# A change to a kernel

A Trainium2 kernel in raw Bass. Each change is traced through the code before it is run; then its result is given, and at the end why.

## The inputs

From the reference program:

~~~python
kernel_name = 'mk_flamingo_gated_d1_seqx_r4_28e059'
~~~

The reference program's inputs, by name, type and shape:

~~~text
x: float32 [16, 256, 512]
ctx_2048: float32 [16, 256, 512]
g_xattn: float32 [1]
g_ffn: float32 [1]
L0_xattn_time_decay: float32 [512]
L0_xattn_time_first: float32 [512]
L0_ffn_router: float32 [512, 8]
L0_ffn_w_up_gate: float32 [8, 512, 704]
L0_ffn_w_down: float32 [8, 352, 512]
L0_ffn_shared_w_up_gate: float32 [512, 2816]
L0_ffn_shared_w_down: float32 [1408, 512]
~~~

## The kernel

This version passes the check below. Parts that the changes do not touch are left out, as marked.

~~~python
from collections import namedtuple
from contextlib import ExitStack
import concourse.bass as bass
from concourse import mybir
F32, F16, U32 = mybir.dt.float32, mybir.dt.float16, mybir.dt.uint32
ALU, ACT, AX = mybir.AluOpType, mybir.ActivationFunctionType, mybir.AxisListType
P = 128
BATCH, STEPS, D = 16, 256, 512
KT = D // P
TILES = BATCH * STEPS // P
UNITS = BATCH
UT = STEPS // P
UN = UT * P
GT = 4
GROUPS = TILES // GT
NTOK = TILES * P
SEG = P + 1
E, TOPK, I, J = 8, 2, 352, 1408
CAP = -(-(NTOK * TOPK * 5) // (E * 4))
ET = CAP // P
CH = 256
EC = CAP // CH
IT = -(-I // P)
IM = [min(P, I - P * m) for m in range(IT)]
JT = J // P
EPS = 1e-5
WS = 2.0 ** 7
HS = 2.0 ** 4
TRASH = E * CAP
WCH = 2 * KT + IT
NPOS = NTOK * TOPK // P + E - 1
START = [max(0, NPOS - ET * (E - e)) for e in range(E)]
HOMES = 3
STAGED = 8
LOAD_AHEAD = 4
SECOND = 5
TABLE_AT = 9
SECOND_AT = {2: [0], 3: [1, 2], 4: [3], 5: [4], 6: [5, 6], 7: [7], 8: [8, 9], 9: [10]}
EARLY = 2
EARLY_SLOTS = [(v, m) for v in (12, 13, 14) for m in (0, 5, 7, 10)][:WCH]
EARLY_AT = {slot: q for q, slot in enumerate(EARLY_SLOTS)}
EARLY_LOAD_AT = {((v, m + 1) if m + 1 < JT else (v + 1, 0)): q + 2 for q, (v, m) in enumerate(EARLY_SLOTS) if q + 2 < WCH}
SMALL = 9728
TABS = 6
PSTEPS = 8
PMADE = 10
CMADE = 6 + 6 + 4 + E - 1
HELD = 3
FIRST_HELD = UNITS - HELD
HTILES = HELD * UT
SP_N = 3
LOOP = (1, 6)
STAGE_AT = {
    "stats_x": (-21, -16),
    "norm_k": (-19, -13),
    "turn_k": (-18, -12),
    "factors": (-16, -10),
    "turn_v": (-16, -10),
    "den": (-14, -9),
    "num": (-13, -8),
    "divide": (-12, -7),
    "turn_y": (-11, -6),
    "add_y": (-10, -5),
    "norm_x2": (-9, -4),
    "split_x": (-8, -3),
    "logits": (-6, -1),
    "choose": (-6, 1),
}
UP_HI_AT = {(-2, 5): [0], (-2, 7): [1], (-2, 8): [2], (-2, 10): [3], (-1, 1): [4], (-1, 4): [5], (-1, 5): [6],
            (-1, 6): [7], (-1, 9): [8], (-1, 10): [9], (0, 1): [10]}
UP_LO_AT = {(-2, 7): [0], (-2, 9): [1], (-1, 2): [2], (-1, 4): [3], (-1, 5): [4], (-1, 9): [5], (-1, 10): [6],
            (0, 0): [7], (0, 2): [8], (0, 4): [9], (0, 5): [10]}
DN_HI_AT = {(0, 5): [0], (0, 6): [1], (0, 7): [2], (0, 9): [3], (0, 10): [4, 5], (1, 0): [6], (1, 1): [7],
            (1, 3): [8], (1, 5): [9], (1, 6): [10]}
DN_LO_AT = {(0, 7): [0], (0, 8): [1], (0, 9): [2], (0, 10): [3], (1, 0): [4, 5], (1, 2): [6, 7], (1, 4): [8],
            (1, 5): [9], (1, 7): [10]}
W_LOAD_AT = {(-2, 6): [4, 5], (-2, 9): [6, 7], (-1, 1): [8], (-1, 2): [9, 10]}
D_LOAD_AT = {(0, 3): range(0, 4), (0, 4): range(4, 8), (0, 5): range(8, JT)}
class Unit(namedtuple("Unit", "n i")):
    @property
    def v(self):
        return 2 * self.n + self.i
    @property
    def par(self):
        return self.i % 2
    @property
    def half(self):
        return self.n + self.i // 2
    @property
    def fixed(self):
        return isinstance(self.n, int)
    def shift(self, d):
        return Unit(self.n, self.i + d)
    def exists(self):
        return not self.fixed or 0 <= self.v < UNITS
    def tile(self, k):
        return UT * self.v + k
class Route(namedtuple("Route", "i base c0 nt at")):
    @property
    def pre(self):
        return self.nt + 2
    @property
    def end(self):
        return self.base + self.pre + 8
def group_route(g):
    return Route(g, 14 * g, GT * g, GT, 0)
LAST = [Route(GROUPS - 1, 14 * (GROUPS - 1), TILES - GT, UT, 0), Route(GROUPS, 14 * (GROUPS - 1) + 12, TILES - UT, UT, UT)]
def tiles_at(stage, u, s):
    return [(u.shift(-(o // JT)), k) for k, o in enumerate(STAGE_AT[stage])
            if o % JT == s and u.shift(-(o // JT)).exists()]
def key(u, s):
    return (u.v, s) if u.fixed else None
def build(nc, x, ctx_in, g_x, g_f, t_decay, t_first, router, w_ug, w_dn, s_ug, s_dn, out):
    es = ExitStack()
    with es:
        def sb(name, shape, dt):
            return es.enter_context(nc.sbuf_tensor(name, shape, dt))
        def pb(name, shape):
            return es.enter_context(nc.psum_tensor(name, shape, F32))
        def sem(name):
            return es.enter_context(nc.semaphore(name))
        xhl_d = nc.dram_tensor("xhl_d", (NTOK, 2 * D), F16, kind="Internal").ap()
        moe_d = nc.dram_tensor("moe_d", (NTOK + 4 * P, D), F32, kind="Internal").ap()
        slot_d = nc.dram_tensor("slot_d", (TRASH + TOPK * NTOK, 2), F32, kind="Internal").ap()
        acc = sb("acc", [P, TILES * D], F32)
        wreg = sb("wreg", [P, JT * 3 * 1024], F16)
        HW = JT * 2 * UN
# ... lines 128 to 142 left out
        def carve(words):
            a = wkv[:, at[0]:at[0] + words]
            at[0] += words
            return a
        ctxb = [carve(D) for _ in range(2)]
        kbuf = carve(D)
        ek = carve(D)
# ... lines 150 to 156 left out
        UW = 2 * 2 * KT * I
        EW = UW + IT * 2 * D
# ... lines 159 to 175 left out
        def freed(words):
            a = acc[:, fr[0]:fr[0] + words]
            fr[0] += words
            return a
        gidx = freed(NPOS).bitcast(U32)
        didx = freed(NPOS).bitcast(U32)
        wslot = freed(NPOS)
        assert fr[0] <= FIRST_HELD * UT * D
        wst = [acc[:, 2 * EW // 2 + D * r:2 * EW // 2 + D * (r + 1)] for r in range(2)]
        assert 2 * EW // 2 + 2 * D <= SMALL
        fr[0] = SMALL
        def small(words, rows=E * ET):
            return freed(words)[0:rows]
# ... lines 189 to 253 left out
        PU = [pb(f"PU{r}", [P, 2 * UN]) for r in range(3)]
        PD = [pb(f"PD{r}", [P, 512]) for r in range(2)]
        PT = pb("PT", [P, 512])
        PR = pb("PR", [P, 512])
        PL = pb("PL", [P, 512])
# ... lines 259 to 261 left out
        exps = sem("exps"); consts = sem("consts"); rhi = sem("rhi"); rlo = sem("rlo")
        x_in = [[sem(f"x_in{p}{k}") for k in range(UT)] for p in range(2)]; v_in = [sem(f"v_in{r}") for r in range(2)]
        bn_done = [sem(f"bn{n}") for n in range(2)]; inv_done = [sem(f"inv{n}") for n in range(2)]
        k_norm = sem("k_norm"); k_turned = sem("k_turned"); v_turned = sem("v_turned"); v_used = sem("v_used")
        ek_ready = sem("ek_ready"); k2_ready = sem("k2_ready")
        d_used = sem("d_used"); scanned_d = sem("scanned_d"); summed_d = sem("summed_d"); nd_ready = sem("nd_ready")
# ... lines 268 to 288 left out
        def chunk_home(w):
            if w < WCH:
                return w % 2, 16 * (w // 2 + 1)
            if w < EARLY * WCH:
                n = w - WCH
                return 2 + n % SECOND, 16 * (n // SECOND + 1)
            n = w - EARLY * WCH
            return 2 + SECOND + n % STAGED, 16 * (n // STAGED + 1)
        def chunks_at(t):
            n, m = divmod(t - 1, ET)
            if not 0 <= n < E - EARLY:
                return []
            return [(n + EARLY, q) for q in range(WCH) if (q // 2 if q < 6 else q - 3) == m]
        ew_in = [sem(f"ew_in{r}") for r in range(2 + SECOND + STAGED)]
        ew_hi = sem("ew_hi"); ew_lo = sem("ew_lo")
# ... lines 304 to 309 left out
        def acc_tile(c):
            return acc[:, bass.ds(c * D, D)]
        block = es.enter_context(nc.Block())
        x_rows, ctx_rows, out_rows = (t.rearrange("b t d -> (b t) d") for t in (x, ctx_in, out))
        ug_v = s_ug.rearrange("(k p) (g m c) -> p g m k c", p=P, g=2, m=JT)
        dn_v = s_dn.rearrange("(j p) c -> p j c", p=P)
        MOE_PARTS = FIRST_HELD + 1
        EARLY_PARTS = 11
        up_set = [(PU[0], PU[1]), (PU[2], PL)]
        def ring_of(u, m):
            n = JT * u.v + m
            if m >= SP_N:
                return n - SP_N + 1
            if u.fixed and u.v == 0:
                return None
            return JT * (u.v - 1) + max(q for q in range(JT) if q % SP_N == m) + 1
        @block.sync
        def _(sp):
            def wait_alone(s, v):
                sp.wait_ge(s, v)
                sp.sem_inc(sp_waits, 1)
            def load_x(u, k):
                c = u.tile(k)
                sp.dma_start(acc_tile(c), x_rows[bass.ds(c * P, P), :]).then_inc(x_in[u.par][k], 16)
            def load_ctx(c, r):
                sp.dma_start(ctxb[r], ctx_rows[bass.ds(c * P, P), :]).then_inc(v_in[r], 16)
            def load_u(m):
                for g in range(2):
                    sp.dma_start(ust[m][:, g], ug_v[:, g, m]).then_inc(wu_in[m], 16)
            def load_d(j):
                sp.dma_start(dst[j], dn_v[:, j]).then_inc(wd_in[j], 16)
            def turn_and_store(u, k):
                c = u.tile(k)
                wait_alone(xlo_ready, c + 1)
                if not (u.fixed and u.v < 2):
                    wait_alone(up_ready, JT * (u.v - 1))
                sp.dma_start_transpose(
                    xT[:, u.par, :, :, k * P:(k + 1) * P].rearrange("p h k t -> p (h k) t"), x16[k]).then_inc(x_turned[k], 16)
                sp.dma_start(xhl_d[bass.ds(c * P, P), :], x16[k]).then_inc(xhl_stored[k], 16)
            def start_sums(u):
                wait_alone(down_added, UT * u.v + UT)
                sp.dma_start(moe_d[bass.ds(u.v * UN, UN), :].rearrange("(j p) d -> p j d", p=P),
                             acc[:, bass.ds(u.v * UT * D, UT * D)].rearrange("p (j d) -> p j d", j=UT)).then_inc(moe_started, 16)
            def load_chunk(e, q):
                w = WCH * e + q
                r = chunk_home(w)[0]
                if e == 0 and w >= 2:
# ... lines 357 to 361 left out
                if q < 2 * KT:
                    k, g = q // 2, q % 2
                    sp.dma_start(wst[r][:, 0:I], w_ug[e, k * P:(k + 1) * P, g * I:(g + 1) * I]).then_inc(ew_in[r], 16)
                else:
                    j = q - 2 * KT
                    sp.dma_start(wst[r][0:IM[j], :], w_dn[e, j * P:j * P + IM[j], :]).then_inc(ew_in[r], 16)
            def unit(u, first=0):
                for s in range(first, JT):
                    if s == 1 and not (u.fixed and not 2 <= u.v < FIRST_HELD + 2):
                        start_sums(u.shift(-2))
                    for v, k in tiles_at("turn_v", u, s):
                        if v.shift(1).exists():
                            wait_alone(v_turned, v.tile(k) + 1)
                            load_ctx(v.tile(k) + 2, k)
                    for m in W_LOAD_AT.get(key(u, s), ()):
                        load_u(m)
                    for v, k in tiles_at("split_x", u, s):
                        turn_and_store(v, k)
                        if v.shift(2).exists():
                            if u.fixed and u.v in (1, 2):
                                sp.wait_ge(wd_lo, 5 if u.v == 1 and k == 0 else 6 if u.v == 1 else JT)
                                sp.wait_ge(wu_lo, JT)
                            load_x(v.shift(2), k)
# ... lines 385 to 388 left out
                    if key(u, s) == (0, 7):
                        sp.wait_ge(pmade, PMADE)
                        sp.dma_start(moe_d[NTOK - HTILES * P:NTOK + 4 * P, :].rearrange("(p a) (b c) -> p (a b) c", p=P, c=P),
                                     zeros[:, :].unsqueeze(1).to_broadcast([P, (HTILES + 4) * KT, P])).then_inc(moe_started, 16)
            for k in range(UT):
                load_x(Unit(0, 0), k)
                load_ctx(k, k)
            load_u(0)
            for k in range(UT):
                load_x(Unit(0, 1), k)
            for m in range(1, 4):
# ... lines 400 to 412 left out
            def turn_slots(t):
                sp.wait_ge(gathered[t % 4], 16 * (t // 4 + 1))
                if t >= 4:
                    wait_alone(eup_ready, t - 3)
                sp.dma_start_transpose(xgT[:, t % 4].rearrange("p h k t -> p (h k) t"), xg[t % 4]).then_inc(xg_turned[t % 4], 16)
# ... lines 418 to 435 left out
            for lo in range(0, held, held // 2):
                sp.dma_start(out_rows[lo:lo + held // 2, :].rearrange("(p a) d -> p (a d)", p=P),
                             moe_d[lo:lo + held // 2, :].rearrange("(p a) d -> p (a d)", p=P)).then_inc(out_stored, 16)
            for c in range(FIRST_HELD * UT, TILES):
                sp.wait_ge(combined, HTILES)
                sp.wait_ge(down_added, c + 1)
# ... lines 442 to 448 left out
        def _(pool):
            made_n = [0]
            def chain(ins):
                made_n[0] += 1
                ins.then_inc(pmade, 1)
                pool.wait_ge(pmade, made_n[0])
# ... lines 455 to 474 left out
            def wait_alone(s, v):
                pool.wait_ge(s, v)
                pool.sem_inc(pool_waits, 1)
            def inv_std(n, c):
                wait_alone(bn_done[n], 2 * c + 2)
                if not (isinstance(c, int) and c == 0):
                    wait_alone((k_norm, xhi_ready)[n], c)
                pool.tensor_scalar(ve[:, n:n + 1], mv[:, n, 1:2], EPS, None, ALU.add).then_inc(inv_done[n], 1)
                pool.wait_ge(inv_done[n], 3 * c + 1)
                pool.tensor_tensor(rstd[:, n:n + 1], ve[:, n:n + 1], mhalf[:, :], ALU.pow).then_inc(inv_done[n], 1)
                wait_alone(inv_done[n], 3 * c + 2)
                pool.tensor_scalar(nmr[:, n:n + 1], mv[:, n, 0:1], rstd[:, n:n + 1], -1.0, ALU.mult,
                                   ALU.mult).then_inc(inv_done[n], 1)
# ... lines 488 to 501 left out
            def add_den(c):
                pool.wait_ge(d_used, c + 1)
                pool.wait_ge(scanned_d, c + 1)
                pool.tensor_tensor(nd[:, 1], nd[:, 1], scan_out[:, 1, :, 0:P], ALU.add).then_inc(summed_d, 1)
            def add_num(c):
                pool.wait_ge(scanned, c + 1)
                pool.tensor_tensor(nd[:, 0], nd[:, 0], scan_out[:, 0, :, 0:P], ALU.add).then_inc(summed, 1)
            def send_slots(r, t):
                if t == 0:
                    wait_alone(rsteps, r.end)
                for k in range(TOPK):
                    pool.indirect_dma_start(
                        out=slot_d, out_offset=bass.IndirectOffsetOnAxis(ap=sidx[:, 2 * (r.at + t) + k:2 * (r.at + t) + k + 1], axis=0),
                        in_=stw[:, k, r.at + t, :], in_offset=None).then_inc(slots_sent, 16)
            def split_up_lo(m):
                pool.wait_ge(wu_hi, m + 1)
                pool.tensor_tensor(sU[:, m, :, 1], ust[m], sU[:, m, :, 0], ALU.subtract).then_inc(wu_lo, 1)
            def split_down_lo(m):
                pool.wait_ge(wd_hi, m + 1)
                pool.tensor_tensor(sD[:, m, 1], dst[m], sD[:, m, 0], ALU.subtract).then_inc(wd_lo, 1)
            def hidden_lo(u, m):
                n = JT * u.v + m
                r = m % SP_N
                pool.wait_ge(hhi_ready, n + 1)
                pool.tensor_tensor(hh[:, u.par, m, 1, :], srng[:, r, :], hh[:, u.par, m, 0, :], ALU.subtract).then_inc(hlo_ready, 1)
            def unit(u, first=0):
                for s in range(first, JT):
# ... lines 529 to 532 left out
                    for v, k in tiles_at("factors", u, s):
                        factors(v.tile(k))
                    for v, k in tiles_at("den", u, s):
                        add_den(v.tile(k))
                    for v, k in tiles_at("num", u, s):
                        add_num(v.tile(k))
                    for v, k in tiles_at("add_y", u, s):
                        inv_std(1, v.tile(k))
# ... lines 541 to 546 left out
                    for v, k in tiles_at("stats_x", u, s):
                        inv_std(0, v.tile(k))
# ... lines 549 to 560 left out
            def keep(ins):
                tables[0] += 1
                ins.then_inc(cmade, 1)
                pool.wait_ge(cmade, tables[0])
            def count_from(out, base, pattern, lanes=0):
                keep(pool.iota(out, pattern=pattern, base=base, channel_multiplier=lanes, allow_small_or_imprecise_dtypes=True))
            def expert_tables():
                pool.wait_ge(moe_started, 16 * (EARLY_PARTS + 1))
                keep(pool.memset(sel, 1.0))
                keep(pool.affine_select(out=sel, in_=sel, compare_op=ALU.is_ge, fill=0.0, base=0,
                                        pattern=[[-ET, E]], channel_multiplier=1))
                keep(pool.affine_select(out=sel, in_=sel, compare_op=ALU.is_ge, fill=0.0, base=ET - 1,
                                        pattern=[[ET, E]], channel_multiplier=-1))
                count_from(own_tile[:, 0:E], 0, [[ET, E]], -1)
                count_from(own_tile[:, E:2 * E], 0, [[-ET, E]], 1)
                count_from(multiples, 0, [[P, ET]])
            def place_tables():
                count_from(places, 1, [[1, NPOS]])
                count_from(earliest, START[1] + 1 - ET, [[ET, E]])
                keep(pool.tensor_scalar(earliest, earliest, 1.0, None, ALU.max))
                count_from(home_row, 0, [[0, HOMES], [-1, HOMES], [0, ET]])
                count_from(landed, -16, [[16, (NPOS + 1) // 2], [0, 2]])
                count_from(spare_rows, 2 * P, [[0, (NPOS + 1) // 2], [P, 2]])
            def home_tables():
                count_from(lane, 0, [[1, P]])
                pool.memset(ones, 1.0).then_inc(cmade, 1)
                pool.memset(one, 1.0).then_inc(cmade, 1)
                tables[0] += 2
                keep(pool.memset(home_of, float((E - 1) % HOMES)))
                for e in range(E - 2, -1, -1):
                    keep(pool.affine_select(out=home_of, in_=home_of, compare_op=ALU.is_ge, fill=float(e % HOMES),
                                            base=-ET * (e + 1), pattern=[[0, 1]], channel_multiplier=1))
# ... lines 593 to 613 left out
            def gather_rows(t):
                if t >= 4:
                    pool.wait_ge(xg_turned[t % 4], 16 * (t // 4))
                pool.indirect_dma_start(
                    out=xg[t % 4], out_offset=None, in_=xhl_d,
                    in_offset=bass.IndirectOffsetOnAxis(ap=gidx[:, t:t + 1], axis=0)).then_inc(gathered[t % 4], 16)
            AHEAD = 7
            for t in range(AHEAD):
# ... lines 622 to 638 left out
        def _(act):
# ... lines 640 to 644 left out
            act.wait_ge(consts, 2)
            act.activation(decay[:, :, 1], PR[:, KT:2 * KT], ACT.Exp).then_inc(exps, 1)
            act.wait_ge(exps, 1)
            act.activation(decay[:, :, 2], decay[:, :, 1], ACT.Exp, scale=-1.0).then_inc(exps, 1)
            act.activation(e12[:, :, :], e12[:, :, :], ACT.Exp).then_inc(exps, 1)
            def wait_alone(s, v):
                act.wait_ge(s, v)
                act.sem_inc(act_waits, 1)
            def split_down_hi(m):
                act.wait_ge(wd_in[m], 16)
                act.activation(dst[m], dst[m], ACT.Copy, scale=WS).then_inc(wd_sc, 1)
                act.wait_ge(wd_sc, m + 1)
                act.activation(sD[:, m, 0], dst[m], ACT.Copy).then_inc(wd_hi, 1)
            def split_up_hi(m):
                act.wait_ge(wu_in[m], 32)
                act.activation(ust[m], ust[m], ACT.Copy, scale=WS).then_inc(wu_sc, 1)
                act.wait_ge(wu_sc, m + 1)
                act.activation(sU[:, m, :, 0], ust[m], ACT.Copy).then_inc(wu_hi, 1)
            def norm_k(c):
                if not (isinstance(c, int) and c == 0):
                    wait_alone(k_turned, c)
                wait_alone(inv_done[0], 3 * c + 3)
                act.activation(kbuf, acc_tile(c), ACT.Identity, bias=nmr[:, 0:1], scale=rstd[:, 0:1]).then_inc(k_norm, 1)
            def exp_k(c):
                act.wait_ge(k_turned, c + 1)
                if not (isinstance(c, int) and c == 0):
                    act.wait_ge(k2_ready, c)
                act.activation(ek, PT[:, :], ACT.Exp).then_inc(ek_ready, 1)
            def norm_x2(u, k):
                c = u.tile(k)
                if not (u.fixed and u.v == 0):
                    wait_alone(xlo_ready, c - 1)
                    wait_alone(xhl_stored[k], 16 * u.v)
                    wait_alone(x_turned[k], 16 * u.v)
                wait_alone(inv_done[1], 3 * c + 3)
                act.activation(xln[k], acc_tile(c), ACT.Identity, bias=nmr[:, 1:2], scale=rstd[:, 1:2]).then_inc(xln_ready, 1)
                act.activation(x16[k][:, 0:D], acc_tile(c), ACT.Identity, bias=nmr[:, 1:2],
                               scale=rstd[:, 1:2]).then_inc(xhi_ready, 1)
            def gate_factors():
                act.wait_ge(const_in, 16 * 3)
                act.activation(gates[:, 2:4], gates[:, 0:2], ACT.Tanh).then_inc(exps, 1)
                act.activation(rt_w[:, 0], rt_f[:, :, :], ACT.Copy, scale=WS).then_inc(rhi, 1)
            def exp_diff(r):
                act.wait_ge(diff_ready, r.i + 1)
                act.activation(wexp[:, 1, 0:r.nt], wexp[:, 0, 0:r.nt], ACT.Exp, scale=1.0 / WS).then_inc(wexp_ready, 1)
            def hidden_silu(u, m):
                n = JT * u.v + m
                r = m % SP_N
                act.wait_ge(up_ready, n + 1)
                free = ring_of(u, m)
                if free is not None:
                    act.wait_ge(hlo_ready, free)
                act.activation(srng[:, r, :], PU[r][:, 0:UN], ACT.Silu, scale=1.0 / WS).then_inc(silu_done, 1)
            def hidden_hi(u, m, buf):
                n = JT * u.v + m
                r = m % SP_N
                if m == 0:
# ... lines 702 to 705 left out
                    elif buf < 2:
                        act.wait_ge(down_ready, UT * (u.v - 1))
                    else:
                        act.wait_ge(wd_lo, JT)
# ... lines 710 to 712 left out
            def buf_of(u):
                return 2 if u.fixed and u.v == UNITS - 1 else u.par
            def unit(u, first=0, also=None):
                for s in range(first, JT):
                    for v, k in tiles_at("norm_x2", u, s):
                        norm_x2(v, k)
                    for v, k in tiles_at("norm_k", u, s):
                        norm_k(v.tile(k))
                    for v, k in tiles_at("turn_k", u, s):
                        exp_k(v.tile(k))
# ... lines 723 to 741 left out
            def weights_hi(e, q):
                r, n = chunk_home(WCH * e + q)
                act.wait_ge(ew_in[r], n)
                if q < 2 * KT:
                    act.activation(eU[e % HOMES][:, q % 2, 0, q // 2], wst[r][:, 0:I], ACT.Copy, scale=WS).then_inc(ew_hi, 1)
                else:
                    j = q - 2 * KT
                    act.activation(eD[e % HOMES][0:IM[j], j, 0], wst[r][0:IM[j], :], ACT.Copy, scale=WS).then_inc(ew_hi, 1)
            def early_hi(v, m):
                if (v, m) in EARLY_AT:
                    weights_hi(0, EARLY_AT[v, m])
# ... lines 753 to 760 left out
            def second_hi(m):
                for q in SECOND_AT.get(m, ()):
                    weights_hi(1, q)
            unit(Unit(0, UNITS - 1), 0, second_hi)
            hidden_hi(Unit(0, UNITS - 1), JT - 1, 2)
            def expert_silu(t):
                act.wait_ge(eup_ready, t + 1)
                if t >= 2:
                    act.wait_ge(eh_turned, t - 1)
                act.activation(eh[:, t % 2, 0:I], up_set[t % 2][0][:, 0:I], ACT.Silu, scale=1.0 / WS).then_inc(esilu_done, 1)
            def expert_hi(t):
                act.wait_ge(eh_turned, t + 1)
                act.activation(ehT[:, t % 2, 0, :], PR[:, 0:IT * P], ACT.Copy).then_inc(ehhi_ready, 1)
            def stage_out(t):
                act.wait_ge(edown_ready, t + 1)
                if t >= 3:
                    act.wait_ge(rows_added[(t - 3) % 2], 16 * (1 + (t - 3) // 2))
                act.activation(ostage[t % 3], PD[t % 2][:, :], ACT.Copy, scale=wslot[:, t:t + 1]).then_inc(ostaged, 1)
# ... lines 779 to 789 left out
        def _(pe):
            def turn(dst, src):
                for kt in range(KT):
                    mm = pe.transpose(dst[:, kt * P:(kt + 1) * P], src[:, kt * P:(kt + 1) * P], ident[:, :])
                return mm
            def turn_k(u, k):
                c = u.tile(k)
                pe.wait_ge(k_norm, c + 1)
                if not (u.fixed and u.v == 0):
                    pe.wait_ge(x2_done, c - 1)
                elif k == 1:
                    pe.wait_ge(ek_ready, 1)
                turn(PT, kbuf).then_inc(k_turned, 1)
            def turn_v(u, k):
                c = u.tile(k)
                if not (u.fixed and u.v == 0 and k == 0):
                    pe.wait_ge(v_used, c)
                else:
                    pe.wait_ge(exps, 3)
                pe.wait_ge(v_in[k], 16 * (u.v + 1))
                turn(PR, ctxb[k]).then_inc(v_turned, 1)
            def turn_y(u, k):
                c = u.tile(k)
                pe.wait_ge(y_done, c + 1)
                if u.fixed and u.v == UNITS - 1 and k == 1:
                    pe.wait_ge(x2_done, c)
                else:
                    pe.wait_ge(ek_ready, c + 2)
                turn(PT, nd[:, 0].rearrange("p k t -> p (k t)")).then_inc(y_turned, 1)
            def logits(u, k):
                c = u.tile(k)
                pe.wait_ge(x_turned[k], 16 * (u.v + 1))
                if isinstance(c, int) and c == 0:
                    pe.wait_ge(rlo, 1)
                else:
                    pe.wait_ge(logits_taken, c)
                if k == 1 and u.fixed and u.v == UNITS - 1:
                    pe.wait_ge(rsteps, LAST[0].base + LAST[0].pre + 1)
                elif k == 1 and u.par == 0 and not (u.fixed and u.v == 0):
                    r = group_route(u.half - 1)
                    pe.wait_ge(rsteps, r.base + r.pre + 1)
                for hl in range(2):
                    for kt in range(KT):
                        mm = pe.matmul(PL[:, 0:2 * E], xT[:, u.par, hl, kt, k * P:(k + 1) * P], rt_w[:, :, kt, :],
                                       start=(hl == 0 and kt == 0), stop=(hl == 1 and kt == KT - 1))
                mm.then_inc(logits_ready, 1)
            def positions(r, taken):
                pe.wait_ge(rsteps, r.base + r.pre)
                pe.wait_ge(logits_taken, taken)
                pe.matmul(PL[:, 0:r.nt * E], pref[:, 0, :], ohs[:, 0:r.nt, :], start=True, stop=False)
                pe.matmul(PL[:, 0:r.nt * E], pref[:, 1, :], ohx[:, 0:r.nt, :], start=False, stop=True).then_inc(pos_ready, 1)
            def up_pair(u, m, attend, attend_late):
                n = JT * u.v + m
                r = m % SP_N
                if m == 0:
                    for k in range(UT):
                        pe.wait_ge(x_turned[k], 16 * (u.v + 1))
                if u.fixed and u.v == 0:
# ... lines 848 to 863 left out
            def turn_table():
                pe.wait_ge(slots_back, 16)
                pe.wait_ge(v_used, TILES)
                pe.wait_ge(psteps, PSTEPS + 2)
                pe.matmul(PR[:, 0:NPOS], tokt[:, :, 0], Pm, start=True, stop=False)
                pe.matmul(PR[:, 0:NPOS], lane, spare, start=False, stop=False)
                pe.matmul(PR[:, 0:NPOS], ones, spare_at, start=False, stop=True).then_inc(slots_turned, 1)
                pe.matmul(PR[:, NPOS:2 * NPOS], tokt[:, :, 1], Pm, start=True, stop=True).then_inc(slots_turned, 1)
            def count_all():
                r = LAST[1]
                pe.wait_ge(rsteps, r.base + r.pre + 2)
                pe.matmul(PL[0:E * ET, 0:E], pref[:, 1, 0:E * ET], ohx[:, 0, :], start=True, stop=True).then_inc(counts_ready, 1)
            def place_homes():
                pe.wait_ge(psteps, PSTEPS)
                pe.matmul(PL[0:1, E:E + NPOS], home_of, Pm, start=True, stop=True).then_inc(homes_turned, 1)
                pe.matmul(PL[0:1, E + NPOS:E + 2 * NPOS], one, Pm, start=True, stop=True).then_inc(homes_turned, 1)
            def down_block(u, j):
                if u.fixed and u.v == 0:
                    pe.wait_ge(wd_lo, j + 1)
                elif j == 0:
                    pe.wait_ge(down_added, UT * u.v)
                pe.wait_ge(hlo_ready, JT * u.v + j + 1)
                for t in range(UT):
                    for a, b in ((0, 0), (0, 1), (1, 0)):
                        mm = pe.matmul(PD[t][:, :], hh[:, u.par, j, a, t * P:(t + 1) * P], sD[:, j, b, :],
                                       start=(j == 0 and a + b == 0), stop=(j == JT - 1 and a == 1))
                    if j == JT - 1:
                        mm.then_inc(down_ready, 1)
            def unit(u, first=0):
                for s in range(first, JT):
                    for v, k in tiles_at("turn_k", u, s):
                        turn_k(v, k)
                    def attend():
                        for v, k in tiles_at("turn_v", u, s):
                            turn_v(v, k)
                        for v, k in tiles_at("logits", u, s):
                            logits(v, k)
                        if u.fixed and u.v >= UNITS - 2:
                            if s == (7 if u.v == UNITS - 2 else 1):
                                positions(LAST[u.par], TILES - 1 + u.par)
                            if u.v == UNITS - 1 and s == 3:
                                count_all()
                            if u.v == UNITS - 1 and s == 5:
                                place_homes()
                        elif u.par == 1 and s == 8 and not (u.fixed and u.v < 0):
                            positions(group_route(u.half), UT * u.v + 3)
                    def attend_late():
                        for v, k in tiles_at("turn_y", u, s):
                            turn_y(v, k)
                    if u.fixed and u.v < 0:
                        attend()
                        attend_late()
                    else:
                        if u.fixed and u.v == UNITS - 1 and s == TABLE_AT:
                            turn_table()
                        up_pair(u, s, attend, attend_late)
# ... lines 920 to 924 left out
            pe.wait_ge(tab_in, 32)
            pe.transpose(PR[:, 0:2 * KT], tab_rows, ident[0:2 * KT, 0:2 * KT]).then_inc(tab_turned, 1)
            unit(Unit(0, -2), 1)
            for v in range(-1, 2):
# ... lines 929 to 934 left out
            def home_at(t):
                return pe.value_load(homes[0:1, t:t + 1], min_val=0, max_val=HOMES - 1)
            def weights(h, lo, rows, cols):
                return home[0:rows, bass.ds(h, 1), lo:lo + cols].rearrange("p n c -> p (n c)")
            def expert_up(t, h, between):
                for e in range(E):
# ... lines 941 to 956 left out
            def turn_hidden(t):
                pe.wait_ge(eh_ready, t + 1)
                if t > 0:
                    pe.wait_ge(ehlo_ready, t)
                for m in range(IT):
                    mm = pe.transpose(PR[:, m * P:(m + 1) * P], eh[:, t % 2, m * P:(m + 1) * P], ident[:, :])
                mm.then_inc(eh_turned, 1)
            def expert_down(t, h):
                pe.wait_ge(ehlo_ready, t + 1)
                if t >= 2:
                    pe.wait_ge(ostaged, t - 1)
                for m in range(IT):
                    M = IM[m]
                    for a, b in ((0, 0), (0, 1), (1, 0)):
                        mm = pe.matmul(PD[t % 2][:, :], ehT[0:M, t % 2, a, m * P:(m + 1) * P],
                                       weights(h, UW + (m * 2 + b) * D, M, D),
                                       start=(m == 0 and a + b == 0), stop=(m == IT - 1 and a == 1))
                mm.then_inc(edown_ready, 1)
            def held_down(u, t):
                PX = (PD, (PT, PR))[u % 2][t]
                if u == UNITS - 1:
                    pe.wait_ge(down_added, UT * (u - 2) + t + 1)
                buf = 2 if u == UNITS - 1 else u % 2
                pe.wait_ge(hlo_ready, JT * (u + 1))
                for j in range(JT):
                    for a, b in ((0, 0), (0, 1), (1, 0)):
                        mm = pe.matmul(PX[:, :], hh[:, buf, j, a, t * P:(t + 1) * P], sD[:, j, b, :],
                                       start=(j == 0 and a + b == 0), stop=(j == JT - 1 and a == 1))
                mm.then_inc(down_ready, 1)
            pe.wait_ge(x2_done, TILES)
            held_down(FIRST_HELD, 0)
            pe.wait_ge(gidx_ready, 3)
            pe.wait_ge(down_added, FIRST_HELD * UT)
            pe.wait_ge(homes_ready, 1)
            pe.wait_ge(h_ready, JT * UNITS)
# ... lines 992 to 1001 left out
            for u in range(FIRST_HELD + 1, UNITS):
                if u % 2 == 0:
                    pe.wait_ge(ostaged, NPOS)
                for t in range(UT):
                    held_down(u, t)
        @block.vector
        def _(dve):
            def wait_alone(s, v):
                dve.wait_ge(s, v)
                dve.sem_inc(dve_waits, 1)
            def decay_table():
                dve.wait_ge(exps, 2)
                dve.tensor_copy(decay[:, :, 3:SEG], decay[:, :, 2].unsqueeze(2).to_broadcast([P, KT, SEG - 3])).then_inc(tabs, 1)
                dve.tensor_copy(decay[:, :, 1], decay[:, :, 2]).then_inc(tabs, 1)
                dve.memset(decay[:, :, 0], 0.0).then_inc(tabs, 1)
                dve.memset(lt[:, :], 0.0).then_inc(tabs, 1)
                dve.memset(topv[:, :], 0.0).then_inc(tabs, 1)
                dve.wait_ge(tabs, TABS - 1)
            def gate_table():
                dve.wait_ge(exps, 4)
                dve.tensor_scalar(gates[:, 0:1], gates[:, 3:4], 1.0 / (WS * HS), None, ALU.mult).then_inc(tabs, 1)
                dve.wait_ge(rhi, 1)
                dve.scalar_tensor_tensor(out=rt_w[:, 1], in0=rt_f[:, :, :], scalar=WS, in1=rt_w[:, 0],
                                         op0=ALU.mult, op1=ALU.subtract).then_inc(rlo, 1)
                dve.wait_ge(tabs, TABS)
            dve.wait_ge(tab_turned, 1)
            dve.tensor_scalar(e12[:, 1, :], PR[:, 0:KT], 0.0, None, ALU.min).then_inc(consts, 1)
            dve.tensor_scalar(e12[:, 0, :], PR[:, 0:KT], 0.0, -1.0, ALU.max, ALU.mult).then_inc(consts, 1)
            def stats(c, n):
                if not (isinstance(c, int) and c == 0):
                    wait_alone(inv_done[n], 3 * c)
                dve.bn_stats(bn[:, n, :], acc_tile(c)).then_inc(bn_done[n], 1)
                wait_alone(bn_done[n], 2 * c + 1)
                dve.bn_aggr(mv[:, n, :], bn[:, n, :]).then_inc(bn_done[n], 1)
            def stats_x(u, k):
                wait_alone(x_in[u.par][k], 16 * (u.half + 1))
                stats(u.tile(k), 0)
            def den(u, k):
                c = u.tile(k)
                v = PR[:, :].rearrange("p (k t) -> p k t", k=KT)
                dve.wait_ge(k2_ready, c + 1)
                if k == 0:
                    dve.memset(scan_in[:, :, :, 0], 0.0).then_inc(carried, 1)
                    dve.memset(nd[:, 1, :, 0], 1.0).then_inc(nd_ready, 1)
                else:
                    dve.wait_ge(scanned, c)
                    dve.tensor_copy(scan_in[:, :, :, 0], scan_out[:, :, :, P]).then_inc(carried, 1)
                    dve.sem_inc(nd_ready, 1)
                dve.wait_ge(v_turned, c + 1)
                dve.wait_ge(nd_ready, c + 1)
                if not (u.fixed and u.v == 0 and k == 0):
                    dve.wait_ge(y_turned, c)
                dve.tensor_tensor(nd[:, 0], v, nd[:, 1], ALU.mult).then_inc(d_used, 1)
                dve.wait_ge(carried, c + 1)
                if not (u.fixed and u.v == 0 and k == 0):
                    dve.wait_ge(summed, c)
                dve.tensor_tensor_scan(scan_out[:, 1].rearrange("p k s -> p (k s)"), decay.rearrange("p k s -> p (k s)"),
                                       scan_in[:, 1].rearrange("p k s -> p (k s)"), 0.0, ALU.mult, ALU.add).then_inc(scanned_d, 1)
            def num(u, k):
                c = u.tile(k)
                v = PR[:, :].rearrange("p (k t) -> p k t", k=KT)
                dve.tensor_tensor(scan_in[:, 0, :, 1:SEG], v, scan_in[:, 1, :, 1:SEG], ALU.mult).then_inc(v_used, 1)
                dve.wait_ge(v_used, c + 1)
                dve.tensor_tensor_scan(scan_out[:, 0].rearrange("p k s -> p (k s)"), decay.rearrange("p k s -> p (k s)"),
                                       scan_in[:, 0].rearrange("p k s -> p (k s)"), 0.0, ALU.mult, ALU.add).then_inc(scanned, 1)
            def divide(c):
                wait_alone(summed_d, c + 1)
                dve.reciprocal(nd[:, 1], nd[:, 1]).then_inc(rcp_done, 1)
                dve.wait_ge(rcp_done, c + 1)
                dve.wait_ge(summed, c + 1)
                dve.tensor_tensor(nd[:, 0], nd[:, 0], nd[:, 1], ALU.mult).then_inc(y_done, 1)
            def add_y(c):
                dve.wait_ge(y_turned, c + 1)
                dve.scalar_tensor_tensor(out=acc_tile(c), in0=PT[:, :], scalar=gates[:, 2:3], in1=acc_tile(c),
                                         op0=ALU.mult, op1=ALU.add).then_inc(x2_done, 1)
                wait_alone(x2_done, c + 1)
                stats(c, 1)
            def split_x(u, k):
                c = u.tile(k)
                dve.wait_ge(xln_ready, c + 1)
                dve.wait_ge(xhi_ready, c + 1)
                dve.tensor_tensor(x16[k][:, D:2 * D], xln[k], x16[k][:, 0:D], ALU.subtract).then_inc(xlo_ready, 1)
            def choose_experts(c):
                dve.wait_ge(logits_ready, c + 1)
                dve.tensor_reduce(lt[:, :], PL[:, 0:2 * E].rearrange("p (n e) -> p e n", n=2), AX.X, ALU.add).then_inc(logits_taken, 1)
                wait_alone(logits_taken, c + 1)
                dve.max(top8[:, :], lt[:, :]).then_inc(top_steps, 1)
                wait_alone(top_steps, 4 * c + 1)
                dve.max_index(top8i[:, :], top8[:, :], lt[:, :]).then_inc(top_steps, 1)
                dve.wait_ge(top_steps, 4 * c + 2)
                dve.tensor_copy(topv[:, bass.ds(2 * c, 2)], top8[:, 0:2]).then_inc(top_steps, 1)
                dve.tensor_copy(topi[:, bass.ds(2 * c, 2)], top8i[:, 0:2]).then_inc(top_steps, 1)
            def hidden(u, m):
                n = JT * u.v + m
                r = m % SP_N
                dve.wait_ge(silu_done, n + 1)
                dve.scalar_tensor_tensor(out=srng[:, r, :], in0=PU[r][:, UN:2 * UN], scalar=HS / WS, in1=srng[:, r, :],
                                         op0=ALU.mult, op1=ALU.mult).then_inc(h_ready, 1)
            def hidden_lo(u, m, buf):
                n = JT * u.v + m
                r = m % SP_N
                dve.wait_ge(hlo_ready, n)
                dve.wait_ge(hhi_ready, n + 1)
                dve.tensor_tensor(hh[:, buf, m, 1, :], srng[:, r, :], hh[:, buf, m, 0, :], ALU.subtract).then_inc(hlo_ready, 1)
            def slot_indices():
                dve.wait_ge(slots_turned, 2)
                dve.wait_ge(moe_started, 16 * MOE_PARTS)
                dve.memset(eh[:, :, I:IT * P], 0.0)
                dve.tensor_scalar(gidx[:, :], PR[:, 0:NPOS], NTOK + 0.25, NTOK - 0.75, ALU.add, ALU.min).then_inc(gidx_ready, 1)
                dve.tensor_scalar(didx[:, :], PR[:, 0:NPOS], NTOK + 0.25, None, ALU.add).then_inc(gidx_ready, 1)
                dve.tensor_scalar(wslot[:, :], PR[:, NPOS:2 * NPOS], gates[:, 0:1], None, ALU.mult).then_inc(gidx_ready, 1)
            def pstep(n, ins):
                ins.then_inc(psteps, 1)
                wait_alone(psteps, n)
# ... lines 1116 to 1130 left out
            def place_drains():
                pstep(12, dve.tensor_tensor(begins, places[0:1].unsqueeze(2).to_broadcast([1, NPOS, E]),
                                           counts[0:1, 1 + E:1 + 2 * E].unsqueeze(1).to_broadcast([1, NPOS, E]), ALU.is_equal))
                pstep(13, dve.tensor_reduce(begin, begins, AX.X, ALU.max))
                dve.scalar_tensor_tensor(out=drains, in0=begin, scalar=16.0, in1=landed[:, 1:1 + NPOS],
                                         op0=ALU.mult, op1=ALU.add).then_inc(drains_ready, 1)
            def place_experts():
                dve.wait_ge(homes_turned, 2)
                pstep(9, dve.tensor_scalar(spare, PL[0:1, E + NPOS:E + 2 * NPOS], 1.0, -1.0, ALU.subtract, ALU.mult))
                pstep(10, dve.tensor_tensor(spare_at, spare, spare_rows[:, 0:NPOS], ALU.mult))
                pstep(11, dve.scalar_tensor_tensor(out=no_home, in0=PL[0:1, E + NPOS:E + 2 * NPOS], scalar=1.0, in1=no_home,
                                                  op0=ALU.subtract, op1=ALU.mult))
                dve.tensor_tensor(homes, PL[0:1, E:E + NPOS], no_home, ALU.add).then_inc(homes_ready, 1)
            def add_down(c, t, PX):
                dve.wait_ge(down_ready, c + 1)
                dve.scalar_tensor_tensor(out=acc_tile(c), in0=PX[t][:, :], scalar=gates[:, 0:1], in1=acc_tile(c),
                                         op0=ALU.mult, op1=ALU.add).then_inc(down_added, 1)
            def step(r, n, ins):
                ins.then_inc(rsteps, 1)
                wait_alone(rsteps, r.base + n)
            def tstep(r, n, ins):
                ins.then_inc(tr_steps, 1)
                wait_alone(tr_steps, 10 * r.i + n)
            def chosen(t, r):
                return t[:, bass.ds(2 * r.c0, 2 * r.nt)].rearrange("p (t n) -> p n t", n=2)
            def route_choices(r):
                wait_alone(top_steps, 4 * (r.c0 + r.nt))
                vg, tg, nt = chosen(topv, r), chosen(topi, r), r.nt
                dve.tensor_tensor(wexp[:, 0, 0:nt], vg[:, 1], vg[:, 0], ALU.subtract).then_inc(diff_ready, 1)
                for k in range(TOPK):
                    step(r, 1 + k, dve.tensor_tensor(oh[:, k, 0:nt], tg[:, k].unsqueeze(2).to_broadcast([P, nt, E]),
                                                     iotae[:, :].unsqueeze(1).to_broadcast([P, nt, E]), ALU.is_equal))
                step(r, 3, dve.tensor_tensor(ohs[:, 0:nt, :], oh[:, 0, 0:nt], oh[:, 1, 0:nt], ALU.add))
                for t in range(1, nt):
                    dve.tensor_tensor(ohx[:, t], ohx[:, t - 1], ohs[:, t - 1], ALU.add).then_inc(rsteps, 1)
                    dve.wait_ge(rsteps, r.base + 3 + t)
            def take_positions(r):
                nt, pre = r.nt, r.pre
                wait_alone(pos_ready, r.i + 1)
                step(r, pre + 1, dve.tensor_copy(pos[:, 0:nt, :], PL[:, 0:nt * E].rearrange("p (t e) -> p t e", e=E)))
                step(r, pre + 2, dve.tensor_tensor(ohx[:, 0], ohx[:, nt - 1], ohs[:, nt - 1], ALU.add))
            def count_slots(r):
                nt, pre = r.nt, r.pre
                for k in range(TOPK):
                    step(r, pre + 3 + k, dve.tensor_tensor(sprod[:, k, 0:nt], oh[:, k, 0:nt], pos[:, 0:nt, :], ALU.mult))
                step(r, pre + 5, dve.tensor_reduce(posk[:, :, 0:nt], sprod[:, :, 0:nt, :], AX.X, ALU.add))
                step(r, pre + 6, dve.tensor_scalar(valid[:, :, 0:nt], posk[:, :, 0:nt], float(CAP), None, ALU.is_lt))
                step(r, pre + 7, dve.scalar_tensor_tensor(out=slot[:, :, 0:nt], in0=chosen(topi, r), scalar=float(CAP),
                                                          in1=posk[:, :, 0:nt], op0=ALU.mult, op1=ALU.add))
            def address_slots(r):
                nt, pre, lo = r.nt, r.pre, r.at
                rows = rowid[:, bass.ds(r.c0, nt)]
                if not (isinstance(r.i, int) and r.i == 0):
                    wait_alone(slots_sent, 16 * TOPK * (r.c0 - lo))
                for k in range(TOPK):
# ... lines 1186 to 1196 left out
            def route_slots(r):
                take_positions(r)
                count_slots(r)
                address_slots(r)
            def unit(u, first=0, also=None):
                for s in range(first, JT):
                    if not (u.fixed and u.v < 0):
                        w = u if s > 0 else u.shift(-1)
                        if w.exists():
                            hidden(w, (s - 1) % JT)
                        if u.fixed and u.v == UNITS - 1 and s >= 2:
                            hidden_lo(u, s - 2, 2)
                    if s == 0 and not (u.fixed and not 2 <= u.v < FIRST_HELD + 2):
                        for t in range(UT):
                            add_down(UT * (u.v - 2) + t, t, PD)
                    for v, k in tiles_at("add_y", u, s):
                        add_y(v.tile(k))
                    for v, k in tiles_at("choose", u, s):
                        if k == 1 and not (u.fixed and u.v == UNITS - 1):
                            choose_experts(v.tile(k))
                    if u.fixed and u.v == UNITS - 1 and s == 0:
                        choose_experts(TILES - 1)
                    for v, k in tiles_at("stats_x", u, s):
                        stats_x(v, k)
                    for v, k in tiles_at("split_x", u, s):
                        split_x(v, k)
                    for v, k in tiles_at("divide", u, s):
                        divide(v.tile(k))
                    for v, k in tiles_at("den", u, s):
                        if v.fixed and v.v == 0 and k == 0:
                            decay_table()
                        den(v, k)
                    for v, k in tiles_at("num", u, s):
                        num(v, k)
                        if v.fixed and v.v == 0 and k == 0:
                            gate_table()
                    for v, k in tiles_at("choose", u, s):
                        if k == 0:
                            choose_experts(v.tile(k))
                    if u.fixed and u.v >= UNITS - 2:
                        if s == (5 if u.v == UNITS - 2 else 0):
                            route_choices(LAST[u.par])
                        if s == (8 if u.v == UNITS - 2 else 1):
                            route_slots(LAST[u.par])
                        if u.v == UNITS - 1 and s == 4:
                            place_tiles()
                        if u.v == UNITS - 1 and s == 10:
                            place_drains()
                        if u.v == UNITS - 1 and s == 6:
                            place_experts()
                        if u.v == UNITS - 1 and s == 9:
                            slot_indices()
                    elif u.par == 1 and not (u.fixed and u.v < 0):
                        if s == 7:
                            route_choices(group_route(u.half))
                        if s == 9:
                            take_positions(group_route(u.half))
                            if u.fixed and u.v == UNITS - 3:
# ... lines 1255 to 1269 left out
            def weights_lo(e, q):
# ... lines 1271 to 1273 left out
                if q < 2 * KT:
                    hi, lo = (eU[e % HOMES][:, q % 2, a, q // 2] for a in range(2))
                    dve.scalar_tensor_tensor(out=lo, in0=wst[r][:, 0:I], scalar=WS, in1=hi,
                                             op0=ALU.mult, op1=ALU.subtract).then_inc(ew_lo, 1)
                else:
                    j = q - 2 * KT
                    hi, lo = (eD[e % HOMES][0:IM[j], j, a] for a in range(2))
                    dve.scalar_tensor_tensor(out=lo, in0=wst[r][0:IM[j], :], scalar=WS, in1=hi,
                                             op0=ALU.mult, op1=ALU.subtract).then_inc(ew_lo, 1)
            def early_lo(v, m):
                if (v, m) in EARLY_AT:
                    weights_lo(0, EARLY_AT[v, m])
            for v in range(2 * LOOP[1], UNITS - 1):
                unit(Unit(0, v), 0, lambda m: early_lo(v, m))
            def second_lo(m):
                for q in SECOND_AT.get(m, ()):
                    weights_lo(1, q)
# ... lines 1291 to 1295 left out
            def expert_hidden(t):
                dve.wait_ge(esilu_done, t + 1)
                dve.scalar_tensor_tensor(out=eh[:, t % 2, 0:I], in0=up_set[t % 2][1][:, 0:I], scalar=HS / WS,
                                         in1=eh[:, t % 2, 0:I], op0=ALU.mult, op1=ALU.mult).then_inc(eh_ready, 1)
            def expert_lo(t):
                dve.wait_ge(ehhi_ready, t + 1)
                dve.tensor_tensor(ehT[:, t % 2, 1, :], PR[:, 0:IT * P], ehT[:, t % 2, 0, :], ALU.subtract).then_inc(ehlo_ready, 1)
            for t in range(NPOS + 1):
                if t == 2:
                    add_down(FIRST_HELD * UT, 0, (PT, PR))
                if t >= 1:
                    expert_hidden(t - 1)
                    expert_lo(t - 1)
                for e, q in chunks_at(t):
                    weights_lo(e, q)
            add_down(FIRST_HELD * UT + 1, 1, (PT, PR))
            wait_alone(down_added, FIRST_HELD * UT + 2)
            dve.wait_ge(sums_in, 16)
            for t in range(HTILES):
                c = FIRST_HELD * UT + t
                dve.tensor_tensor(acc_tile(c), sums[:, t], acc_tile(c), ALU.add).then_inc(combined, 1)
            dve.wait_ge(combined, HTILES)
            for c in range(FIRST_HELD * UT + 2, TILES):
                add_down(c, c % UT, (PD, (PT, PR))[c // UT % 2])
_INS = ["x", "ctx_2048", "g_xattn", "g_ffn", "L0_xattn_time_decay", "L0_xattn_time_first", "L0_ffn_router",
        "L0_ffn_w_up_gate", "L0_ffn_w_down", "L0_ffn_shared_w_up_gate", "L0_ffn_shared_w_down"]
def kernel(**inputs):
# ... lines 1323 to 1327 left out
    for name in _INS:
        a = np.ascontiguousarray(inputs[name])
        arrays[f"in_{name}"] = a
        args.append(nc.dram_tensor(f"in_{name}", a.shape, mybir.dt.from_np(a.dtype), kind="ExternalInput").ap())
    args.append(nc.dram_tensor("out_0", (BATCH, STEPS, D), F32, kind="ExternalOutput").ap())
# ... lines 1333 to 1335 left out
~~~

## The check

Each version is built for the chip and then run in the instruction-level simulator with its race detector on. The run must end, and the outputs must be finite and agree with the reference within bounds. A version can fail by a data race, a semaphore race, a deadlock, NaN or inf, wrong values, a read of memory that it has not written, or a refusal by the build. The simulator fills memory that was never written with NaN and refuses most reads of bytes that still belong to an earlier tile. The race detector takes semaphore waits and drains, with what follows from them, as order. Queue order serves between TensorE's matmuls and transposes, except in the row-tile case below; on another engine it does not order a compute instruction's write after an earlier compute instruction's read, whatever the distance. It also counts as data races, when nothing orders them, two engines on one PSUM bank and 32-partition quadrant, reads included; two matmuls from different row tiles of one tiling mode into one bank and quadrant; and two Pool instructions in which different Q7 cores both read or both write the same 16 partitions, the cores being counted from each operand's start partition. A wait on an engine's compute instruction covers its earlier compute instructions. Most reads of SBUF or PSUM bytes last written under another tensor's name are refused, padding included.

## Change 1, to the kernel above

~~~diff
--- before.py
+++ after.py
@@ -46,6 +46,8 @@
 PMADE = 10
 CMADE = 6 + 6 + 4 + E - 1
 HELD = 3
+PE_TURNED = 2
+SQ = 32
 FIRST_HELD = UNITS - HELD
 HTILES = HELD * UT
 SP_N = 3
@@ -332,7 +334,13 @@
                 c = u.tile(k)
                 sp.dma_start(acc_tile(c), x_rows[bass.ds(c * P, P), :]).then_inc(x_in[u.par][k], 16)
             def load_ctx(c, r):
-                sp.dma_start(ctxb[r], ctx_rows[bass.ds(c * P, P), :]).then_inc(v_in[r], 16)
+                if isinstance(c, int) and c < UT * PE_TURNED:
+                    sp.dma_start(ctxb[r], ctx_rows[bass.ds(c * P, P), :]).then_inc(v_in[r], 16)
+                else:
+                    for q in range(P // SQ):
+                        sp.dma_start(ctxb[r][q * SQ:(q + 1) * SQ, :].rearrange("p (k b j) -> p k b j", k=KT, j=SQ),
+                                     ctx_rows[bass.ds(c * P, P), :].rearrange("(b i) (k q j) -> q i k b j", i=SQ, k=KT, j=SQ)[q]
+                                     ).then_inc(v_in[r], 16)
             def load_u(m):
                 for g in range(2):
                     sp.dma_start(ust[m][:, g], ug_v[:, g, m]).then_inc(wu_in[m], 16)
@@ -895,7 +903,8 @@
                         turn_k(v, k)
                     def attend():
                         for v, k in tiles_at("turn_v", u, s):
-                            turn_v(v, k)
+                            if v.fixed and v.v < PE_TURNED:
+                                turn_v(v, k)
                         for v, k in tiles_at("logits", u, s):
                             logits(v, k)
                         if u.fixed and u.v >= UNITS - 2:
@@ -1057,6 +1066,11 @@
                     dve.wait_ge(summed, c)
                 dve.tensor_tensor_scan(scan_out[:, 1].rearrange("p k s -> p (k s)"), decay.rearrange("p k s -> p (k s)"),
                                        scan_in[:, 1].rearrange("p k s -> p (k s)"), 0.0, ALU.mult, ALU.add).then_inc(scanned_d, 1)
+            def turn_v(u, k):
+                c = u.tile(k)
+                dve.wait_ge(v_used, c)
+                dve.wait_ge(v_in[k], 64 * (u.v + 1) - 48 * PE_TURNED)
+                dve.transpose(PR[:, :], ctxb[k]).then_inc(v_turned, 1)
             def num(u, k):
                 c = u.tile(k)
                 v = PR[:, :].rearrange("p (k t) -> p k t", k=KT)
@@ -1230,6 +1244,9 @@
                         num(v, k)
                         if v.fixed and v.v == 0 and k == 0:
                             gate_table()
+                    for v, k in tiles_at("turn_v", u, s):
+                        if not (v.fixed and v.v < PE_TURNED):
+                            turn_v(v, k)
                     for v, k in tiles_at("choose", u, s):
                         if k == 0:
                             choose_experts(v.tile(k))
~~~

### Trace

1. The diff, hunk by hunk.
 - Constants: `PE_TURNED = 2`, `SQ = 32`.
 - `load_ctx`: tiles c < 4 keep one DMA. Later tiles use four DMAs into 32-partition bands of `ctxb[r]`, each adding 16 to `v_in[r]`.
 - PE `attend`: `turn_v` runs only for units 0 and 1.
 - New DVE `turn_v`: waits on `v_used` and `v_in[k]`, reads `ctxb[k]`, writes PSUM `PR`, adds to `v_turned`.
 - DVE `unit`: calls it after the `num` loop of the same slot, for units 2 to 15.

2. Does the block transpose give the full transpose? The Trainium skill's VectorE page says the VectorE transpose works on independent 32×32 blocks, so out[32q+j, 32B+i] = in[32q+i, 32B+j]. `den` and `num` need PR[32q+j, 128k+32b+i] = ctx[32b+i, 128k+32q+j]. Hence the buffer must hold in[32q+i, 128k+32b+j] = ctx[32b+i, 128k+32q+j]. The destination view is `"p (k b j) -> p k b j"`, with b = 512/(4·32) = 4. The source is `"(b i) (k q j) -> q i k b j"` indexed at q, giving element (i,k,b,j) = ctx[32b+i, 128k+32q+j]. These match. Example: q=3, k=1, b=2, i=5, j=7 puts token 69, channel 231 at partition 101, column 199. The transpose moves it to partition 103, column 197 = 128+69, and channel 231 = 128+103. The values are right.

3. Operand legality. Both source and destination patterns are [32,4,4,32], the last dim contiguous (128 bytes). Partitions are stepped by dim 0 alone on the SBUF side. Each DMA has 512 short runs, 16 per partition row, far under 65,535 per engine. The pattern has four dims as written; the Trainium skill does not say that four are refused for a copy. The transpose has fp32 SBUF input and output to one 2 KiB PSUM bank, 512 fp32 words. VectorE may write 4-byte dtypes there, and both dimensions divide by 32.

4. Counts on `v_in[k]`. Unit 0 adds 16 and unit 1 adds 16; units 2 on add 64 each. Through unit v the total is 32+64(v-1) = 64v-32. The wait is `64 * (u.v + 1) - 48 * PE_TURNED` = 64v-32. For v=2 this is 96, for v=8 it is 480, for v=15 it is 928. The selector agrees: v=1, k=0 loads c=4, the first banded tile, and a symbolic c in the loop is always above 4. The PE wait for unit 1 is still 32. Could a later tile's increments fill an earlier wait? SP issues tile c+2 only after `wait_alone(v_turned, c + 1)`, and that turn follows the complete wait for tile c. The four DMAs of one tile share a semaphore but only their full sum is awaited, so partial increments decide nothing.

5. Who turns which tile, and when. Offsets (-16,-10) give s=6 of unit v-2 for k=0 and s=1 of unit v-1 for k=1. PE turns (1,0) at unit -1 s=6 and (1,1) at unit 0 s=1. DVE starts with (2,0) at unit 0 s=6, then (2,1) at unit 1 s=1 and (3,0) at unit 1 s=6; the loop begins with (3,1) in unit 2. The last is (15,1) at unit 14 s=1. Each tile is turned once.

6. `v_turned` passes from PE to DVE. Could DVE's increment to 5 precede PE's to 4? DVE `turn_v` for c=4 waits `v_used` ≥ 4, made by `num` of tile 3, which follows `den`'s `wait_ge(v_turned, 4)`. The two producers are ordered, and no wait can be met by the wrong one.

7. PR hazards. The new write for tile c must follow the reads of tile c-1 by `den` (`d_used`) and `num` (`v_used`). `dve.wait_ge(v_used, c)` names `num`'s read, and a wait covers the engine's earlier instructions, so `den`'s read is included. Read after write: `den` waits `v_turned` ≥ c+1 and `num` comes later. PE's write of tile 3 precedes tile 4's by step 6. PE next writes PR in `turn_table`, behind `wait_ge(v_used, TILES)`. The prologue's reads of PR were already fenced by PE's wait on `exps` 3 for tile 0. No two engines meet in that bank in the middle.

8. DVE order against deadlock. `num` of (v+1,1) is at unit v s=3, and `turn_v` (v+2,0) is at s=6, then its `den` at s=8 and `num` at s=9. `turn_v` (v+1,1) is at s=1, its `den` at s=2, `num` at s=3. Each wait on `v_used` looks backward and each `den` follows its turn.
 DVE also waits on SP for `ctxb` now. In unit v s=6 it needs tile (v+2,0), issued by SP in unit v-1 s=6, after DVE's own (or PE's) earlier turn. SP's waits before that are `down_added` from unit v-1 s=0 and `xlo_ready` from its s=3, both earlier on DVE. The k=1 load is issued in SP unit v s=1 and used a unit later. SP's waits on `wd_lo` and `wu_lo` in unit 1 rest on split work placed by unit 1 s=0. No cycle in the printed parts.

9. `ctxb` reuse: tile c+2 overwrites `ctxb[k]` after `v_turned` ≥ c+1, whose increment is on the reading transpose. The four bands cover all 128 partitions and 512 columns, so no old or unwritten bytes are read.

10. Waits removed from PE: `v_used` and `v_in`. Did other PE writes lean on them? `PT` has `x2_done` ≥ c-1 in `turn_k` and `ek_ready` ≥ c+2 in `turn_y`. Sequence y(2v+2), k(2v+4), y(2v+3), k(2v+5): each names the preceding reader. `PL` uses `logits_taken` and `rsteps`; `PD` uses `down_added`. `up_pair`'s waits for PU are partly left out. `den` used `v_turned` as cover for earlier PE work too, but its overwrite of `nd[:, 0]` has its own `y_turned` wait.

11. `scan_in` and `scan_out` are untouched by the turn. Guards for a late reuse of the `wkv` region are in omitted lines and cannot be judged.

12. Forecast. The riskiest new access is DVE's write to PR over tile c-1, closed by `dve.wait_ge(v_used, c)`. Remaining risks are the four-dim DMA pattern at build and omitted guards that leaned on PE having read `ctxb`. No fault is found in the printed lines; a pass is expected.

Verdict before the run: it passes the check (chance of passing: 79 in 100).

### Result

The version passed the check. It also gave the right result on a Trainium2 chip.

## Why change 1 passed

A near version deadlocked:

~~~text
DeadlockException: Deadlock detected!
simulate(): machine quiescent with 5 timeline(s) still parked — deadlock:
  Core 0: DVE waits for an instruction of its own.
  The program has branches, so an instruction said to be still to come may never run.
  Core 0: DVE is stuck at I-21596 (EventSemaphore, just before kernel.py:1023): tabs (Sem108) is 1 and must be >= 6. DVE I-21597 (TensorCopy, kernel.py:1023) would add 1, but comes 1 instruction after this wait, on the same engine; 4 more instructions would add to it.
[cut]
~~~

From that version to this one:

~~~diff
--- before.py
+++ after.py
@@ -1243,9 +1243,9 @@
                     for v, k in tiles_at("num", u, s):
                         num(v, k)
+                        if v.fixed and v.v == 0 and k == 0:
+                            gate_table()
                     for v, k in tiles_at("turn_v", u, s):
                         if not (v.fixed and v.v < PE_TURNED):
                             turn_v(v, k)
-                        if v.fixed and v.v == 0 and k == 0:
-                            gate_table()
                     for v, k in tiles_at("choose", u, s):
                         if k == 0:
~~~

The easiest place to break the order was the DVE `unit` body, where a new loop `for v, k in tiles_at("turn_v", u, s)` lands beside the `gate_table()` call. `decay_table()` makes five `tabs` increments, and `gate_table()` makes the sixth and then waits `dve.wait_ge(tabs, TABS)`, with `TABS = 6`. The DVE queue must therefore emit `decay_table()` first.

In the passing version the call stays under `num(v, k)`. For tile (0, 0) the `num` offset -13 gives unit -2, s=9, after `den` at offset -14, s=8, which emits `decay_table()`.

The near version tests the same condition in the `turn_v` loop. Offset -16 fires there at unit -2, s=6, before `decay_table()`. The message fits exactly. `tabs` is 1, from the gate `tensor_scalar`. The wait needs 6. The next instruction, I-21597, is a `TensorCopy` that would add 1, and four more follow, which are the five increments of `decay_table()`. The deciding rule comes from the code and the message: a DVE wait cannot be met by increments queued behind it on DVE.

The transposed data itself is kept safe by `dve.wait_ge(v_used, c)` before the write to `PR`, and by the `v_in` target 64v-32, which counts one DMA per tile for units 0 and 1 and four per tile from unit 2 on.

The trace in hindsight. The forecast was right. Steps 2, 4 and 7 decided it: block layout, DMA counts and reuse of `PR`.

Step 8 is incomplete where it says "SP's waits before that are `down_added` from unit v-1 s=0 and `xlo_ready` from its s=3, both earlier on DVE". `turn_and_store` also waits `up_ready`, at `JT * (u.v - 1)`, which PE raises. It is harmless: for tile (v, 0) the value is 11(v-1), reached by unit v-2's last pair, which DVE already consumed at unit v-1, s=0.

The trace never looked at the neighbouring `gate_table()` call, whose place the near version's run tests. Steps 10 and 11 lean in part on left-out lines. The result settles the doubts over the four-dim DMA pattern and the omitted guards.

To carry over. When a loop over one pipeline stage is inserted beside a one-time setup call guarded by tile (0, 0), compute the slot in which each enclosing stage first fires, and check that every increment behind the call's own-engine wait is emitted earlier on that queue.
